# A change to a kernel

A Trainium2 kernel in raw Bass. Each change is traced through the code before it is run; then its result is given, and at the end why.

## The inputs

From the reference program:

~~~python
kernel_name = 'mk_perceiver_d1_seqx_r4_8ad4e3'
~~~

The reference program's inputs, by name, type and shape:

~~~text
x: float32 [16, 64, 512]
ctx_512: float32 [16, 1024, 128]
L0_xattn_Wq: float32 [2048, 512]
L0_xattn_w_kc_q: float32 [16, 128, 384]
L0_xattn_w_kc_kv: float32 [16, 128, 128]
L0_xattn_W_qr: float32 [16, 384, 64]
L0_xattn_W_kr: float32 [16, 128, 64]
L0_xattn_Wo: float32 [512, 2048]
L0_attn_w_qkv: float32 [2560, 512]
L0_attn_w_o: float32 [512, 2048]
L0_ffn_gate_weight: float32 [16, 512]
L0_ffn_expert_bias: float32 [16]
L0_ffn_gate_proj: float32 [16, 256, 512]
L0_ffn_up_proj: float32 [16, 256, 512]
L0_ffn_down_proj: float32 [16, 512, 256]
L0_ffn_shared_gate: float32 [256, 512]
L0_ffn_shared_up: float32 [256, 512]
L0_ffn_shared_down: float32 [512, 256]
~~~

## The kernel

This version passes the check below. Parts that the changes do not touch are left out, as marked.

~~~python
from contextlib import ExitStack
import numpy as np
import concourse.bass as bass
from concourse import mybir
F32 = mybir.dt.float32
F32R = mybir.dt.float32r
ALU = mybir.AluOpType
ACT = mybir.ActivationFunctionType
AX = mybir.AxisListType
P = 128
B, S, D = 16, 64, 512
T = B * S
NT = T // P
KC = D // P
EPS = 1e-5
BANK = 512
L, DC, H, R, CQ = 1024, 128, 16, 64, 384
# ... lines 18 to 22 left out
W_A = W_KQ + W_QR + W_Q
W_B = W_KR + W_KV + W_O
HQ, HKV, DH = 32, 4, 64
REP = HQ // HKV
# ... lines 27 to 32 left out
WCH = 5
# ... lines 34 to 41 left out
NE, TOPK, NG, TOPG, I = 16, 4, 4, 2, 256
GS = NE // NG
SCALING = 2.5
NIT = I // P
# ... lines 46 to 62 left out
def f32(ap):
    return ap.bitcast(F32)
# ... lines 65 to 68 left out
def rope_kv(pool, keep, b, j):
# ... lines 70 to 76 left out
    for half in range(2):
        dst = kt.rearrange("p (l h a two) -> p l h a two", h=2, a=quarter, two=2)[:, :, half]
        src = kv.rearrange("p (l h a two) -> p l h a two", h=2, a=quarter, two=2)[:, :, 1 - half]
# ... lines 80 to 84 left out
def build_queries(nc, ctx, sem, t, keep):
    x_d, w_pairs, qe_d = t["x"], t["w_pairs"], t["qe"]
    ident, F, h1T, eps_pow = keep["ident"], keep["F"], keep["h1T"], keep["eps_pow"]
    def sb(name, shape, dt=F32):
        return ctx.enter_context(nc.sbuf_tensor(name, shape, dt))
    XP = 4
    T_AT, C_AT = 4, 6
    raw = [sb(f"wraw{j}", [P, W_A + W_B]) for j in range(2)]
# ... lines 93 to 108 left out
    psT = ctx.enter_context(nc.psum_tensor("psT", [P, BANK], F32))
# ... lines 110 to 135 left out
    def _(sp):
        for a in range(XP):
            part = slice(a * NT // XP, (a + 1) * NT // XP)
            sp.dma_start(x_all[:, part, :], x_d[part].rearrange("t p c -> p t c")).then_inc(x_in[a], 16)
        for j in range(2):
            sp.dma_start(raw[j][:], w_pairs[j]).then_inc(w_in[j], 16)
        sp.dma_start(keep["rope_tab"], t["rope_x"]).then_inc(keep["tab_in"], 16)
        sp.dma_start(keep["kv_raw"], t["ctx"][0]).then_inc(keep["kv_in"], 16)
        sp.sem_inc(stage_out, 32)
        def step(p, j, more):
            if more:
                sp.wait_ge(c_mm, p + 1)
                sp.wait_ge(wB_ready, p + 1)
                sp.dma_start(raw[j][:], w_pairs[p + 2]).then_inc(w_in[j], 16)
# ... lines 150 to 167 left out
    def _(pool):
# ... lines 169 to 176 left out
        def split_low(j, q):
            pool.wait_ge(wB_hi, q + 1)
            pool.tensor_tensor(WB[j].lo, raw[j][:, W_A:], f32(WB[j].hi), ALU.subtract).then_inc(wB_ready, 1)
        pool.sem_inc(keep["rope_done"], 1)
# ... lines 181 to 193 left out
    def _(act):
        def split_high(j, n):
            act.wait_ge(w_in[j], 16 * n)
            act.copy(WB[j].hi, raw[j][:, W_A:]).then_inc(wB_hi, 1)
# ... lines 198 to 246 left out
    def _(dve):
        dve.sem_inc(e_free, 2)
        dve.sem_inc(f_free, 2)
# ... lines 250 to 256 left out
        def norm(tt):
            if tt >= 2:
                dve.wait_ge(h1_turned, tt - 1)
            dve.tensor_scalar(h[tt % 2][:], x_all[:, tt, :], mv[:, tt, 0:1], rstd[:, tt:tt + 1],
                              ALU.subtract, ALU.mult).then_inc(h1_made, 1)
        def fold_c(q):
            dve.wait_ge(c_hi, q + 1)
            dve.tensor_tensor(C.lo[:].rearrange("p k m -> p (k m)"), psC[:],
                              f32(C.hi[:].rearrange("p k m -> p (k m)")), ALU.subtract).then_inc(c_ready, 1)
# ... lines 266 to 268 left out
        for tt in range(NT):
            dve.wait_ge(h1_hi, tt + 1)
            dst = slice(tt * P, (tt + 1) * P)
            dve.tensor_tensor(h1T.lo[:, :, dst], (psE if tt % 2 else psQ)[:, 0, :].rearrange("p (k t) -> p k t", k=KC),
                              f32(h1T.hi[:, :, dst]), ALU.subtract).then_inc(h1_lo, 1)
# ... lines 274 to 277 left out
        def key_low(q):
# ... lines 279 to 281 left out
            dve.tensor_tensor(dst.lo[:, cols], psK[q % 2][:], f32(dst.hi[:, cols]),
                              ALU.subtract).then_inc(turned_free, 1)
        def step(p, ahead):
            for half in range(2):
                cols = slice(half * BANK, (half + 1) * BANK)
                dve.wait_ge(q_hi, 2 * p + half + 1)
                dve.tensor_tensor(Q.lo[:, cols], psQ[:, half], f32(Q.hi[:, cols]),
                                  ALU.subtract).then_inc(q_ready, 1)
# ... lines 290 to 292 left out
            for jj in range(2):
                for half in range(2):
                    bs = slice(half * B // 2, (half + 1) * B // 2)
                    dve.wait_ge(e_hi, 4 * p + 2 * jj + half + 1)
                    dve.tensor_tensor(stage_w[:, 1, bs, jj, :], psE[:, half].rearrange("p (b s) -> p b s", s=S),
                                      f32(stage_w[:, 0, bs, jj, :]), ALU.subtract).then_inc(e_free, 1)
# ... lines 299 to 302 left out
            for jj in range(2):
                dve.wait_ge(f_hi, 2 * p + jj + 1)
                dst = bass.ds(2 * p + jj, 1)
                dve.tensor_tensor(F.lo[:, dst, :], psF[:, jj:jj + 1], f32(F.hi[:, dst, :]),
                                  ALU.subtract).then_inc(f_free, 1)
# ... lines 308 to 313 left out
    def _(pe):
# ... lines 315 to 350 left out
        def step(p, j, ahead, n):
# ... lines 352 to 375 left out
            for jj in range(2):
                pe.wait_ge(f_free, 2 * p + jj + 1)
                kv, wo = W_KR + jj * DC, W_KR + W_KV + jj * D
                mm3(pe, psF[:, jj], WB[j].at(ALL, slice(kv, kv + DC)), WB[j].at(ALL, slice(wo, wo + D)),
# ... lines 380 to 394 left out
def turn_order(c, has_k):
    out = []
    for k in range(LT):
        out.append(("P", k))
        if c >= 2 and has_k and k in K_STEPS:
            out.append(("K", K_STEPS.index(k)))
        if k == R_STEP:
            out.append(("R", 0))
    return out
def turn_counts(has_k):
    at, split = {}, 0
    for c in range(HB):
        for what in turn_order(c, has_k):
            at[(c, *what)] = (len(at), split)
            split += what[0] != "R"
# ... lines 410 to 415 stand in the diff
    qe_d = t["qe"].rearrange("a b d p x -> b d a (p x)")
    def sb(name, shape, dt=F32):
        return ctx.enter_context(nc.sbuf_tensor(name, shape, dt))
# ... lines 419 to 428 left out
    XT, X1, HN = sb("x_tile", [P, D]), sb("x1_tile", [P, D]), sb("h2_tile", [P, D])
    H2 = sb("h2T_tile", [P, 2, D])
# ... lines 431 to 434 left out
    psS = [ctx.enter_context(nc.psum_tensor(f"psS{j}", [P, L], F32)) for j in range(2)]
    psT = [ctx.enter_context(nc.psum_tensor(f"psTr{j}", [P, BANK], F32)) for j in range(2)]
    psV = ctx.enter_context(nc.psum_tensor("psV", [P, BANK], F32))
    psX = ctx.enter_context(nc.psum_tensor("psX", [P, BANK], F32))
# ... lines 439 to 450 left out
    AT = {True: turn_counts(True), False: turn_counts(False)}
# ... lines 452 to 463 left out
    w_in, w_hi, w_ready = keep["wqkv_in"], keep["wqkv_hi"], keep["wqkv_ready"]
    block = ctx.enter_context(nc.Block())
    @block.sync
    def _(sp):
        for done in keep["cleared"]:
            sp.sem_clear(done)
# ... lines 470 to 474 left out
        def fill(r):
            sp.dma_start(t["xs_r"][r], t["zeros"]).then_inc(keep["fill_in"], 16)
        sp.wait_ge(stage_out, 32 * (NP + 1))
# ... lines 478 to 485 stand in the diff
                if not last:
                    sp.wait_ge(s_mm, RT * (HB * i + 3 + j))
                    load_qe(2 * i + 2 + j, j)
# ... lines 489 to 496 stand in the diff
        sp.wait_ge(turned, place(NT - 2, 2, "K", 1, True)[0])
        sp.wait_ge(kv_lo, B - 1)
# ... lines 499 to 503 left out
        for j in range(2):
            sp.wait_ge(w_ready, j + 1)
            sp.dma_start(keep["early"][j], t["w_qkv"][2 + j]).then_inc(w_in[2 + j], 16)
    @block.gpsimd
    def _(pool):
        pool.sem_inc(ct_lo, 1)
        def kv_low(b, j):
            pool.wait_ge(kv_hi, b + 1)
            pool.tensor_tensor(KV[j].lo.rearrange("p l d -> p (l d)"), kr[j],
                               f32(KV[j].hi.rearrange("p l d -> p (l d)")), ALU.subtract).then_inc(kv_lo, 1)
        def ctx_low(n, c):
            cols = (slice((c // 2) * H // 2, (c // 2 + 1) * H // 2), slice((c % 2) * S, (c % 2 + 1) * S))
            pool.wait_ge(ct_hi, n + 1)
            pool.tensor_tensor(CT.lo[:, cols[0], cols[1]], CX[:].rearrange("p (h s) -> p h s", s=S),
                               f32(CT.hi[:, cols[0], cols[1]]), ALU.subtract).then_inc(ct_lo, 1)
# ... lines 519 to 522 left out
        def iteration(i, first, last):
            for c in range(HB):
                n, j, hf, has_k, more = halves(i, c, last)
                if c == 3 and not first:
                    root(i - 1)
                if not (first and c == 0):
# ... lines 529 to 533 left out
                if c < 2 and not last:
                    if first:
# ... lines 536 to 544 left out
    def _(act):
        act.sem_inc(exp_done, 2)
        act.sem_inc(x1_out, 16)
        act.sem_inc(h2_out, 16)
# ... lines 549 to 575 left out
        def turned_k(slot, j, q, count):
            act.wait_ge(turned, count)
            act.copy(KT[j].hi[:, q * BANK:(q + 1) * BANK], psT[slot][:]).then_inc(turned_hi, 1)
# ... lines 579 to 581 left out
        def iteration(i, first, last):
            for c in range(HB):
                n, j, hf, has_k, more = halves(i, c, last)
                for k in range(LT):
                    g = place(i, c, "P", k, has_k)
                    slot = AT[has_k][(c, "P", k)][0] % 2
                    act.wait_ge(turned, g[0])
                    wait(act, pv_done, LT * n + k - PTN + 1 if k >= PTN else LT * n - LT + (LT - 2, LT - 1, LT - 3)[k] + 1)
                    act.copy(PT[k % PTN].hi[:], psT[slot][:]).then_inc(turned_hi, 1)
# ... lines 591 to 599 left out
                    if k == R_STEP:
                        g = place(i, c, "R", 0, has_k)
                        slot = AT[has_k][(c, "R", 0)][0] % 2
                        act.wait_ge(turned, g[0])
                        act.copy(RB[:], psT[slot][:]).then_inc(rows_made, 1)
# ... lines 605 to 621 left out
    def _(dve):
        dve.sem_inc(turned_free, 2)
        dve.sem_inc(cx_done, 1)
        dve.sem_inc(x1_made, 1)
        dve.sem_inc(h2_lo, 1)
# ... lines 627 to 630 left out
        def lo_part(hi_count, out, slot, hi):
            dve.wait_ge(turned_hi, hi_count)
            dve.tensor_tensor(out, psT[slot][:], f32(hi), ALU.subtract).then_inc(turned_free, 1)
# ... lines 634 to 641 left out
        def aggregate(tt):
            dve.wait_ge(ln2, 3 * tt + 1)
            dve.sem_inc(ln2_seen, 1)
# ... lines 645 to 648 left out
        def norm(tt):
            dve.wait_ge(rstd2, tt + 1)
            dve.tensor_scalar(HN[:], X1[:], mv[:, 0:1], rstd[:], ALU.subtract, ALU.mult).then_inc(h2_made, 1)
        def h2_low(tt):
            dve.wait_ge(h2_hi, tt + 1)
            dve.tensor_tensor(H2[:, 1, :].bitcast(F32R), psX[:], H2[:, 0, :], ALU.subtract).then_inc(h2_lo, 1)
        LN_STEPS = {(2, 4): residual, (2, 5): stats, (2, 6): aggregate, (2, 7): variance, (3, 0): norm}
        def wqkv_low(c):
            dve.wait_ge(w_hi, c + 1)
            dve.tensor_tensor(W[c].lo, keep["early"][c], f32(W[c].hi), ALU.subtract).then_inc(w_ready, 1)
# ... lines 659 to 690 left out
        for part in LN_STEPS.values():
# ... lines 692 to 694 left out
    def _(pe):
# ... lines 696 to 703 left out
        def turn(slot, src):
            for q in range(BANK // P):
                last = pe.transpose(psT[slot][:, q * P:(q + 1) * P], src(q), ident[:])
            last.then_inc(turned, 1)
        def turn_k(slot, j, at):
            turn(slot, lambda q: kr[j][:, (4 * at + q) * P:(4 * at + q + 1) * P])
# ... lines 710 to 741 left out
        def iteration(i, first, last):
            for c in range(HB):
                n, j, hf, has_k, more = halves(i, c, last)
                for k in range(LT):
# ... lines 746 to 748 left out
                    if k % 2 == 0 and more:
                        if k == 0 and c == 0:
                            pe.wait_ge(turned_free, FIRST + 2 if first else place(i - 1, 3, "K", 1, True)[2])
# ... lines 752 to 756 left out
                    if c >= 2 and has_k and k in K_STEPS:
                        q = K_STEPS.index(k)
# ... lines 759 to 764 left out
                    heads = HEADS_AT[c].get(k, ()) if c == 3 or not first else ()
# ... lines 766 to 774 left out
                    if not first and (c, k) == TURN_H2_AT:
# ... lines 776 to 778 left out
        tiles(pe, iteration)
        project(NT - 1, range(H // 4, H))
        turn_h2(NT - 1)
# ... lines 782 to 788 stand in the diff
        return ctx.enter_context(nc.sbuf_tensor(name, shape, dt))
    ws = keep["ws"]
    W = [Shared(ws, c * WSZ, (KC, BANK)) for c in range(WCH)]
# ... lines 792 to 798 stand in the diff
    mask_f, mask = sb("mask_f", [P, BANK]), ws[:, AT_CONST:AT_CONST + BANK]
    ident_r = ws[:, AT_CONST + BANK:AT_CONST + BANK + P]
    HT = [shaped(ws[:, AT_KV + j * HTZ:AT_KV + (j + 1) * HTZ], (2, KC, P)) for j in range(2)]
    QR = sb("q_terms", [P, 2, BANK])
    KR = sb("k_terms", [P, 2, HKV * DH])
    QN, KN = sb("q_rope", [P, BANK]), sb("k_rope", [P, HKV * DH])
    QB = [sb(f"qT{j}", [P, REP, 2, S]) for j in range(2)]
    KB = [sb(f"kTs{j}", [P, HKV, S]) for j in range(2)]
    VB = [Shared(ws, AT_VB + j * VBZ, (2, HKV, 2, DH)) for j in range(2)]
# ... lines 808 to 813 left out
    psS = [ctx.enter_context(nc.psum_tensor(f"psSs{j}", [P, REP, S], F32)) for j in range(2)]
    psP = ctx.enter_context(nc.psum_tensor("psP", [P, REP // 2, P], F32))
    psQ = ctx.enter_context(nc.psum_tensor("psQs", [P, BANK], F32))
    psK = ctx.enter_context(nc.psum_tensor("psK", [P, BANK], F32))
    psT, psTk = (ctx.enter_context(nc.psum_tensor(n, [P, BANK], F32)) for n in ("psTq", "psTk"))
    psO = ctx.enter_context(nc.psum_tensor("psO", [P, BANK], F32))
    w_in = keep["wqkv_in"]
    tab_in = sem("tabs_in")
    ht_in, w_hi, w_ready = keep["ht_in"], keep["wqkv_hi"], keep["wqkv_ready"]
# ... lines 823 to 831 left out
    ao_out = keep["ao_out"]
    def order_k(tt):
        return (HKV + 1) * tt
    def order_q(tt, g):
        return (HKV + 1) * tt + g + 1
    def halves(ap):
        return ap.rearrange("p (h two x) -> p h two x", two=2, x=DH // 2)
    def plan(i, v, last):
# ... lines 840 to 845 stand in the diff
        with eng.Fori(1, NT // 2 - 1) as i:
            for v in range(GI):
                step(i, v, False)
        for v in range(GI):
            step(NT // 2 - 1, v, True)
    block = ctx.enter_context(nc.Block())
    @block.sync
    def _(sp):
# ... lines 854 to 865 stand in the diff
                    sp.wait_ge(ao_out[j], 16 * HKV)
                for j in range(2):
                    sp.dma_start(keep["early"][j].rearrange("p k c -> p (k c)"),
                                 t["ao"][j].rearrange("p h x -> p (h x)")).then_inc(keep["a_in"][j], 16)
            if g == 1 and ahead(GI):
                sp.wait_ge(q_mm, u + 3)
                if isinstance(u, int) and u == 1:
                    sp.wait_ge(keep["h2_out"], 16 * NT + 16)
                sp.dma_start(f32(HT[v // HKV]).rearrange("p a k x -> p a (k x)"),
# ... lines 875 to 883 stand in the diff
                         AO[j][:].rearrange("p (a x) -> p a x", x=P)).then_inc(ao_out[j], 16)
        turns(sp, step)
        store(NGRP - 1, NT - 1, HKV - 1, 1)
    @block.gpsimd
    def _(pool):
# ... lines 889 to 910 left out
        def step(i, v, last):
            u, tt, g, ahead = plan(i, v, last)
            if ahead(3):
# ... lines 914 to 927 stand in the diff
            pool.wait_ge(wo_in[c], 16)
            pool.tensor_copy(WO[c].hi, wo_raw[c]).then_inc(wo_hi, 1)
        turns(pool, step)
    @block.scalar
    def _(act):
        def high(c):
            act.wait_ge(w_in[c], 16)
            act.copy(W[c].hi, raw[c]).then_inc(w_hi, 1)
        def turned(order, dst, n):
            act.wait_ge(t_mm, order + 1)
            src = (psT if n == REP else psTk)[:, 0:n * DH].rearrange("p (h b s) -> p h b s", b=2, s=S)
            for a in range(2):
                for b in range(2):
                    rows = slice(b * DH, (b + 1) * DH)
                    to = dst[rows, a:n:2, b, :] if n == REP else dst[rows, a:n:2, :]
                    act.copy(to, src[a * DH:(a + 1) * DH, :, b, :]).then_inc(t_out, 1)
# ... lines 944 to 948 left out
        def v_high(tt, dst):
            act.wait_ge(k_terms, 3 * tt + 3)
            wait(act, pv_mm, HKV * (tt - 1))
            for b in range(2):
                v = psK[b * S:(b + 1) * S, HKV * DH:].rearrange("p (g x) -> p g x", x=DH)
                for a in range(2):
                    act.copy(dst.hi[a * S:(a + 1) * S, b, :, a, :], v).then_inc(v_hi, 1)
        def attn_out(u, i, v):
            act.wait_ge(pv_mm, u + 1)
            wait(act, ao_out[v % 2], 16 * (GI // 2 * i + v // 2))
# ... lines 959 to 967 left out
        turned(order_k(0), KB[0], HKV)
# ... lines 969 to 971 left out
        def step(i, v, last):
            u, tt, g, ahead = plan(i, v, last)
            if g == 1 and ahead(3):
                v_high(tt + 1, VB[1 - v // HKV])
            if ahead(2):
                if g == 2:
                    turned(order_k(tt + 1), KB[1 - v // HKV], HKV)
                turned(order_q(tt + (g + 2) // HKV, (g + 2) % HKV), QB[v % 2], REP)
# ... lines 980 to 984 left out
            if isinstance(u, int) and u == 1:
                act.wait_ge(keep["h2_out"], 16 * NT + 16)
            if not (isinstance(u, int) and u == 0):
# ... lines 988 to 991 left out
    def _(dve):
        def terms(src, dst, rows, scaled, made):
            x, cs, sn = halves(src), halves(dst[:, 0]), halves(dst[:, 1])
# ... lines 995 to 1001 left out
        def terms_k(tt):
            dve.wait_ge(kv_mm, tt + 1)
            wait(dve, k_roped, tt)
            terms(psK[:, 0:HKV * DH], KR, HKV, 1, k_terms)
        def terms_q(u, src=psQ[:]):
# ... lines 1007 to 1009 left out
        def low(c):
            dve.wait_ge(w_hi, c + 1)
            dve.tensor_tensor(W[c].lo, raw[c], f32(W[c].hi), ALU.subtract).then_inc(w_ready, 1)
# ... lines 1013 to 1018 left out
        def v_low(tt, dst):
            dve.wait_ge(v_hi, 4 * tt + 4)
            for b in range(2):
                v = psK[b * S:(b + 1) * S, HKV * DH:].rearrange("p (g x) -> p g x", x=DH)
                for a in range(2):
                    rows = slice(a * S, (a + 1) * S)
                    dve.tensor_tensor(dst.lo[rows, b, :, a, :], v, f32(dst.hi[rows, b, :, a, :]),
                                      ALU.subtract).then_inc(v_lo, 1)
# ... lines 1027 to 1038 left out
        def step(i, v, last):
# ... lines 1040 to 1047 left out
            dve.tensor_tensor(PT[v % 2].lo[:], psP[:], f32(PT[v % 2].hi[:]), ALU.subtract).then_inc(p_lo, 1)
            if last and v - 2 in WO_SPLIT:
                c = WO_SPLIT.index(v - 2)
                dve.wait_ge(wo_hi, c + 1)
                dve.tensor_tensor(WO[c].lo, wo_raw[c], f32(WO[c].hi), ALU.subtract).then_inc(wo_lo, 1)
# ... lines 1053 to 1056 left out
            if last and v == GI - 1:
                dve.wait_ge(wo_hi, HQ // 2 // KC + 1)
                dve.tensor_tensor(AS.lo, a_first, f32(AS.hi), ALU.subtract).then_inc(wo_lo, 1)
        turns(dve, step)
    @block.tensor
    def _(pe):
        def product(tt, j, n, c, out, made):
            pe.wait_ge(w_ready, c + 1)
# ... lines 1065 to 1076 left out
        def turn(dst, src, n, made, count, before):
            pe.wait_ge(made, count)
            wait(pe, t_out, before)
            for q in range(n // 2):
                last = pe.transpose(dst[:, q * P:(q + 1) * P], src[:, q * P:(q + 1) * P], ident[:])
            last.then_inc(t_mm, 1)
        def turn_k(tt):
            turn(psTk, KN, HKV, k_roped, tt + 1, 4 * order_k(tt - 1) + 4)
# ... lines 1085 to 1102 left out
        def values(u, tt, g, j, v_of):
# ... lines 1104 to 1106 left out
            for b in range(2):
                tokens = slice(b * S, (b + 1) * S)
                v = tuple(part[:, b, g].rearrange("p a d -> p (a d)") for part in (v_of.hi, v_of.lo))
# ... lines 1110 to 1122 left out
        def step(i, v, last):
            u, tt, g, ahead = plan(i, v, last)
            g1, kt1 = (g + 1) % HKV, (v + 1) // HKV % 2
            t3, g3 = tt + (g + 3) // HKV, (g + 3) % HKV
            j3, n3 = (v + 3) // HKV % 2, i + 1 + (v + 3) // GI
            if ahead(3):
# ... lines 1129 to 1131 left out
                pe.wait_ge(w_ready, g3 + 2)
                pe.wait_ge(ht_in[j3], 16 * n3)
            for k in range(KC):
# ... lines 1135 to 1139 left out
                if ahead(1) and k == 0:
                    scores_mask(u + 1, tt + (g + 1) // HKV, g1, (v + 1) % 2)
                if ahead(1):
                    scores(g1, (v + 1) % 2, kt1, range(2 * k, 2 * k + 2))
            if ahead(2):
                if g == 2:
                    turn_k(tt + 1)
                turn_q(u + 2, tt + (g + 2) // HKV, (g + 2) % HKV)
            turn_probs(u, v % 2)
            if not (isinstance(u, int) and u == 0):
                values(u - 1, tt if g else tt - 1, (g - 1) % HKV, (v - 1) % 2, VB[(v - 1) // HKV % 2])
        turns(pe, step)
        values(NGRP - 1, NT - 1, HKV - 1, 1, VB[1])
SLOT = 2 * (2 * KC * I + NIT * D)
NSLOT = 5
# ... lines 1155 to 1164 stand in the diff
C_CNT = C_E + NE
C_STEP = C_CNT + NT
C_REAL = C_STEP + NE
C_END = C_REAL + NE
def _route_rows(bias):
    tri = (np.arange(NE)[None, :] < np.arange(NE)[:, None]).astype(np.float32)
    tri_g = (np.arange(NG)[None, :] < np.arange(NG)[:, None]).astype(np.float32)
    slot = np.arange(NE) % NSLOT
    step = np.where(np.arange(NE) == NE - 1, 0, np.where(slot == NSLOT - 1, 1 - NSLOT, 1)) * SLOT
# ... lines 1174 to 1177 left out
def build_moe(nc, ctx, sem, t, keep):
    ident, eps_pow = keep["ident"], keep["eps_pow"]
    a_in, fill_in = keep["a_in"], keep["fill_in"]
    nh = HQ // 2
    hh = nh // 2
    gu = 2 * KC * I
    wcol = gu + NIT * D
    def sb(name, shape, dt=F32):
        return ctx.enter_context(nc.sbuf_tensor(name, shape, dt))
    early, ahead = keep["early_all"], keep["ahead_all"]
    acc = sb("acc", [P, NT, D])
# ... lines 1189 to 1194 left out
    HN = sb("h3_rows", [P, HR, D])
# ... lines 1196 to 1230 left out
    pb = [ctx.enter_context(nc.psum_tensor(f"bank{j}", [P, BANK], F32)) for j in range(8)]
# ... lines 1232 to 1234 left out
    WO = [Shared(WS, c * WSZ, (KC, D)) for c in range(nh // KC)]
    a1 = 2 * nh * D
# ... lines 1237 to 1240 left out
    raw = [ahead[:, j * wcol:(j + 1) * wcol] for j in range(2)]
    shared = 3 * SLOT
    hd0 = 2 * SLOT
    Hd = [WS[:, hd0 + j * NIT * T:hd0 + (j + 1) * NIT * T].rearrange("p (i x) -> p i x", x=T) for j in range(2)]
# ... lines 1245 to 1247 left out
    XT = [tuple(part[:, j * KC:(j + 1) * KC, :] for part in (AS0.hi, AS0.lo)) for j in range(2)]
    ht = h3[1][:, KC - 1, :].rearrange("p (j a i x) -> p j a i x", j=2, a=2, i=NIT)
# ... lines 1250 to 1256 left out
    con_in, gate_in, raw_in = sem("con_in"), sem("gate_in3"), [sem(f"raw_in{j}") for j in range(2)]
    pool_in = [sem(f"pool_in{j}") for j in range(2)]
    a_hi, a_lo, proj_half = sem("a_hi"), sem("a_lo"), sem("proj_half")
    x2_made, ln3, ln3_seen, rstd3, h3_made = sem("x2_made"), sem("ln3"), sem("ln3_seen"), sem("rstd3"), sem("h3_made")
    h3_turned, h3_hi, h3_lo = sem("h3_turned"), sem("h3_hi"), sem("h3_lo")
    gate_hi, gate_lo, logit_mm, sig_made = sem("gate_hi"), sem("gate_lo"), sem("logit_mm"), sem("sig_made")
    route, sel_made, prefix_mm, pos_made = sem("route"), sem("sel_made"), sem("prefix_mm"), sem("pos_made")
# ... lines 1264 to 1270 stand in the diff
    x_in = [sem(f"xs_in{j}") for j in range(XR)]
    x_turned, xt_hi, xt_lo = sem("x_turned"), sem("xt_hi"), sem("xt_lo")
    g_mm, g_silu, g_prod = sem("g_mm"), sem("g_silu"), sem("g_prod")
# ... lines 1274 to 1277 left out
    M = 2 * NIT
    def turned_cols(tt):
        return slice(tt * P, (tt + 1) * P)
    block = ctx.enter_context(nc.Block())
    @block.sync
    def _(sp):
# ... lines 1284 to 1290 left out
        sp.dma_start(raw[0], t["w_exp"][0]).then_inc(raw_in[0], 16)
        sp.dma_start(raw[1], t["w_exp"][1]).then_inc(raw_in[1], 16)
        sp.dma_start(acc[:, NT // 2:, :], t["x1"][NT // 2:].rearrange("t p c -> p t c")).then_inc(x1_in[1], 16)
        for tt in range(2, NT):
            sp.wait_ge(a_lo, 2 * tt - 2)
            if tt == NT - 1:
                for j in range(2):
                    sp.wait_ge(keep["ao_out"][j], 16 * NGRP // 2)
            sp.dma_start(A[tt % 2], t["ao"][tt]).then_inc(a_in[tt % 2], 16)
            if tt == 4:
                sp.wait_ge(sh_lo, 1)
                sp.dma_start(raw[0], t["w_exp"][2]).then_inc(raw_in[0], 16)
# ... lines 1303 to 1305 left out
        def block_at(i):
            return sp.value_load(tab[0:1, 2 * NTILE + i:2 * NTILE + i + 1], min_val=0, max_val=NBLK - 1)
        def landed(i):
            sp.wait_ge(y_out[i % YR], 16 * (i // YR + 1))
            sp.sem_inc(y_landed, 1)
# ... lines 1311 to 1330 left out
    def _(pool):
        def ao_low(q):
            tt, hf = q // 2, q % 2
            pool.wait_ge(a_hi, q + 1)
            pool.tensor_tensor(AS[q][1], A[tt % 2][:, hf * hh:(hf + 1) * hh, :], f32(AS[q][0]),
                               ALU.subtract).then_inc(a_lo, 1)
# ... lines 1337 to 1341 left out
                pool.wait_ge(pos_made, tt + 1)
            pool.indirect_dma_start(rows, bass.IndirectOffsetOnAxis(ap=pos_i[:, tt, k:k + 1], axis=0),
                                    HN[:, tt % HR, :], None).then_inc(scattered[tt % HR], 16)
# ... lines 1345 to 1355 stand in the diff
        pool.wait_ge(fill_in, 16 * NBLK // NT)
        for tt in range(NT):
            root(tt)
# ... lines 1359 to 1367 left out
                scatter(tt - 2, 3)
        for tt in range(NT - 2, NT):
            for k in range(TOPK):
# ... lines 1371 to 1384 stand in the diff
                pool.wait_ge(d_mm, NT)
            else:
# ... lines 1387 to 1397 stand in the diff
            k, tt = g // NT, g % NT
            if tt == 0:
                e = NE - TOPK + k
                pool.wait_ge(y_landed, pool.value_load(cum_i[0:1, e:e + 1], min_val=1, max_val=NTILE + 1))
                pool.sem_inc(gather_free, 1)
# ... lines 1403 to 1409 left out
    def _(act):
# ... lines 1411 to 1421 left out
        act.sem_inc(a_hi, 1)
# ... lines 1423 to 1425 left out
        for tt in range(NT):
# ... lines 1427 to 1434 left out
            if tt == 1:
                act.wait_ge(raw_in[0], 16)
                act.wait_ge(proj_half, 1)
                act.copy(WS[:, shared:shared + wcol], raw[0]).then_inc(sh_hi, 1)
        h3_high(NT - 1)
        act.wait_ge(proj_half, 2 * NT)
        act.wait_ge(raw_in[1], 16)
        act.copy(WS[:, 0:wcol], raw[1]).then_inc(e0_hi, 1)
        sigmoid(NT - 1)
        for m in range(M):
            cols = slice(m // NIT * BANK, (m // NIT + 1) * BANK)
# ... lines 1446 to 1449 left out
            act.copy(Hd[0][:, m % NIT, cols], HF[m % 2]).then_inc(hid_hi, 1)
# ... lines 1451 to 1454 left out
        def silu(i):
            act.wait_ge(g_mm, i + 1)
            wait(act, g_prod, i - 1)
            act.activation(SG[i % 2][:, 0:I], psG[i % 2][:, 0:I], ACT.Silu).then_inc(g_silu, 1)
        def ht_high(i):
            act.wait_ge(h_turned, i + 1)
            wait(act, tile_done, i)
            act.copy(HT[i % 2][0], psHT[i % 2][:, 0:I].rearrange("p (k x) -> p k x", k=NIT)).then_inc(ht_hi, 1)
# ... lines 1463 to 1477 left out
    def _(dve):
# ... lines 1479 to 1486 left out
        def x2_stats(tt):
# ... lines 1488 to 1492 left out
            dve.sem_inc(ln3_seen, 1)
            dve.bn_stats(st[j][:], x2).then_inc(ln3, 1)
            dve.wait_ge(ln3, 3 * tt + 1)
            dve.sem_inc(ln3_seen, 1)
# ... lines 1497 to 1506 left out
        def h3_low(tt):
            dst = turned_cols(tt)
            dve.wait_ge(h3_hi, tt + 1)
            dve.tensor_tensor(h3[1][:, :, dst], psH[tt % 2][:].rearrange("p (k x) -> p k x", k=KC),
                              f32(h3[0][:, :, dst]), ALU.subtract).then_inc(h3_lo, 1)
# ... lines 1512 to 1554 left out
        def table_cols():
# ... lines 1556 to 1571 left out
            dve.sem_inc(cols_made, 1)
# ... lines 1573 to 1576 left out
        def sort_slots(step):
            big = [P, NT, TOPK, TOPK]
            src, dst = ((pos_all, pos_s), (cw, cw_s))[step > 5]
# ... lines 1580 to 1597 left out
        def hidden_low(m):
            cols = slice(m // NIT * BANK, (m // NIT + 1) * BANK)
            dve.wait_ge(hid_hi, m + 1)
            dve.tensor_tensor(Hd[1][:, m % NIT, cols], HF[m % 2], f32(Hd[0][:, m % NIT, cols]),
                              ALU.subtract).then_inc(hid_lo, 1)
        dve.sem_inc(tile_done, 1)
        dve.sem_inc(y_landed, 1)
        dve.wait_ge(gate_hi, 1)
        dve.tensor_tensor(gate.lo[:], gate_f[:], f32(gate.hi[:]), ALU.subtract).then_inc(gate_lo, 1)
        for j in range(2):
            dve.wait_ge(keep["ao_out"][j], 16 * NGRP // 2)
        free(dve.memset(seen[0][:], 0.0))
        dve.wait_ge(con_in, 64)
        for tt in range(NT):
# ... lines 1612 to 1622 left out
            if tt == 1:
                dve.wait_ge(sh_hi, 1)
                dve.tensor_tensor(WS[:, shared + wcol:shared + 2 * wcol], raw[0], f32(WS[:, shared:shared + wcol]),
                                  ALU.subtract).then_inc(sh_lo, 1)
        last = NT - 1
# ... lines 1628 to 1640 left out
        dve.tensor_tensor(WS[:, wcol:2 * wcol], raw[1], f32(WS[:, 0:wcol]), ALU.subtract).then_inc(e0_lo, 1)
# ... lines 1642 to 1649 left out
        def xt_low(i):
            dve.wait_ge(xt_hi, i + 1)
            dve.tensor_tensor(XT[i % 2][1], psXT[i % 2][:].rearrange("p (k x) -> p k x", k=KC), f32(XT[i % 2][0]),
                              ALU.subtract).then_inc(xt_lo, 1)
        def gated(i):
            dve.wait_ge(g_silu, i + 1)
            wait(dve, h_turned, i - 1)
            dve.tensor_tensor(HF[i % 2][:, 0:I], psG[i % 2][:, I:2 * I], SG[i % 2][:, 0:I], ALU.mult).then_inc(g_prod, 1)
        def ht_low(i):
            dve.wait_ge(ht_hi, i + 1)
            dve.tensor_tensor(HT[i % 2][1], psHT[i % 2][:, 0:I].rearrange("p (k x) -> p k x", k=NIT),
                              f32(HT[i % 2][0]), ALU.subtract).then_inc(ht_lo, 1)
# ... lines 1662 to 1683 left out
    def _(pe):
# ... lines 1685 to 1767 left out
        for tt in range(NT):
            if tt % (NT // 2) == 0:
                pe.wait_ge(hid_lo, (tt // (NT // 2) + 1) * NIT)
            wait(pe, acc_made, tt - 1)
            for k in range(NIT):
                cols = turned_cols(tt)
                last = mm3(pe, psD[tt % 2][:], (Hd[0][:, k, cols], Hd[1][:, k, cols]), shared_w(gu + k * D, D),
                           k == 0, k == NIT - 1)
# ... lines 1776 to 1778 left out
        def gate_up(i, off, ks):
# ... lines 1780 to 1784 left out
            for k in ks:
                w = tuple(WS[:, bass.ds(off + (part * wcol + k * 2 * I), 2 * I)] for part in range(2))
# ... lines 1787 to 1789 left out
        def turn_h(i):
            pe.wait_ge(g_prod, i + 1)
            wait(pe, ht_lo, i - 1)
            for k in range(NIT):
                last = pe.transpose(psHT[i % 2][:, k * P:(k + 1) * P], HF[i % 2][:, k * P:(k + 1) * P], ident[:])
            last.then_inc(h_turned, 1)
        def down(i, off):
# ... lines 1797 to 1800 left out
            for k in range(NIT):
                w = tuple(WS[:, bass.ds(off + (part * wcol + gu + k * D), D)] for part in range(2))
                last = mm3(pe, psD[i % 2][:], (HT[i % 2][0][:, k, :], HT[i % 2][1][:, k, :]), w, k == 0, k == NIT - 1)
            last.then_inc(tile_done, 1)
        before = None
        for i in range(NTILE):
            ready = pe.value_load(tab[0:1, i:i + 1], min_val=1, max_val=NE)
            off = pe.value_load(tab[0:1, NTILE + i:NTILE + i + 1], min_val=0, max_val=(NSLOT - 1) * SLOT)
            pe.wait_ge(w_ready, ready)
# ... lines 1810 to 1820 left out
def build(nc, t):
    outer = ExitStack()
    with outer:
        def sem(name):
            return outer.enter_context(nc.semaphore(name))
        first = ExitStack()
        def sem_first(name):
            keep["cleared"].append(first.enter_context(nc.semaphore(name)))
            return keep["cleared"][-1]
        ident = outer.enter_context(nc.sbuf_tensor("ident", [P, P], F32))
        eps_pow = outer.enter_context(nc.sbuf_tensor("eps_pow", [P, 1], F32))
        keep = {"ident": ident, "eps_pow": eps_pow, "cleared": []}
        early = outer.enter_context(nc.sbuf_tensor("early", [P, 4, LT * DC], F32))
        keep["ws"] = outer.enter_context(nc.sbuf_tensor("w_slots", [P, WS_ALL], F32R))
        keep["early_all"] = early[:].rearrange("p a x -> p (a x)")
        keep["early"] = [early[:, 2 * j:2 * j + 2].rearrange("p a (k c) -> p (a k) c", c=BANK) for j in range(2)]
        keep["kv_raw"], keep["kv_term"] = early[:, 0], early[:, 3]
        keep["rope_tab"] = early[:, 1].rearrange("p (a x) -> p a x", a=2)
        for name in ("tab_in", "kv_in", "rope_part", "rope_done", "fill_in", "stage_out", "qe_tail", "turned",
# ... lines 1840 to 1846 stand in the diff
            second = attn.enter_context(nc.sbuf_tensor("kv_rope_second", [P, LT * DC], F32))
            keep["kv_rope"] = [early[:, 2], second[:]]
# ... lines 1849 to 1856 stand in the diff
        keep["ahead"] = [ahead[:, c] for c in range(W_AHEAD)]
# ... lines 1858 to 1863 stand in the diff
    kq = w_kc_q.reshape(NP, 2, P, QT, P).transpose(0, 4, 1, 3, 2).reshape(NP, P, W_KQ)
    qr = W_qr.reshape(NP, 2, QT, P, R).transpose(0, 3, 1, 2, 4).reshape(NP, P, W_QR)
    wq = Wq.reshape(NP, 2, P, D).transpose(0, 2, 1, 3).reshape(NP, P, W_Q)
    kr = W_kr.transpose(0, 2, 1).reshape(NP, P, P)
    kv = w_kc_kv.reshape(NP, 2, P, DC).transpose(0, 2, 1, 3).reshape(NP, P, W_KV)
    wo = Wo.T.reshape(NP, 2, P, D).transpose(0, 2, 1, 3).reshape(NP, P, W_O)
# ... lines 1870 to 1885 left out
def kernel(x, ctx_512, L0_xattn_Wq, L0_xattn_w_kc_q, L0_xattn_w_kc_kv, L0_xattn_W_qr, L0_xattn_W_kr,
# ... lines 1887 to 1898 left out
    gu = np.stack([gates, ups], 1).reshape(NE + 1, 2, I, KC, P).transpose(0, 4, 3, 1, 2)
    dn = downs.reshape(NE + 1, D, NIT, P).transpose(0, 3, 2, 1)
    arrays = {
        "x": A(x).reshape(NT, P, D),
# ... lines 1903 to 1915 left out
        "zeros": np.zeros((NT, P, D), np.float32),
        "w_exp": np.concatenate([gu.reshape(NE + 1, P, 2 * KC * I), dn.reshape(NE + 1, P, NIT * D)], 2),
# ... lines 1918 to 1920 left out
    t = {n: nc.dram_tensor(n, a.shape, F32, kind="ExternalInput").ap() for n, a in arrays.items()}
    t["out"] = nc.dram_tensor("out", (NT, P, D), F32, kind="ExternalOutput").ap()
    t["qe"] = nc.dram_tensor("qe", (2, B, P, NP, 2 * S), F32).ap()
    t["x1"] = nc.dram_tensor("x1", (NT, P, D), F32).ap()
# ... lines 1925 to 1930 stand in the diff
    return r.results[0]["out"].reshape(B, S, D)
~~~

## The check

Each version is built for the chip and then run in the instruction-level simulator with its race detector on. The run must end, and the outputs must be finite and agree with the reference within bounds. A version can fail by a data race, a semaphore race, a deadlock, NaN or inf, wrong values, a read of memory that it has not written, or a refusal by the build. The simulator fills memory that was never written with NaN and refuses most reads of bytes that still belong to an earlier tile.

## Change 1, to the kernel above

~~~diff
--- before.py
+++ after.py
@@ -410,6 +410,7 @@
     return at
 TURNS, SPLITS = len(turn_counts(True)), sum(w[1] != "R" for w in turn_counts(True))
 FIRST = 4
+FILLS = 3
 def build_cross(nc, ctx, sem, t, keep):
     ident, F, eps_pow = keep["ident"], keep["F"], keep["eps_pow"]
     kv_d, x_d, x1_d, h2_d = t["ctx"], t["x"], t["x1"], t["h2T"]
@@ -478,8 +479,9 @@
         load_qe(1, 1)
         sp.dma_start(XT[:], x_d[0]).then_inc(xt_in, 16)
         def iteration(i, first, last):
+            if not (first or last):
+                fill(FILLS * i - FILLS)
             if not last:
-                fill(2 * i)
                 for j in range(2):
                     load_kv(2 * i + 2 + j)
             for j in range(2):
@@ -489,8 +491,8 @@
                 if j == 0 and not first:
                     sp.wait_ge(x1_made, i + 1)
                     sp.dma_start(XT[:], x_d[i]).then_inc(xt_in, 16)
-            if not last:
-                fill(2 * i + 1)
+                if not (first or last):
+                    fill(FILLS * i - FILLS + 1 + j)
         tiles(sp, iteration)
         sp.wait_ge(rope_done, B + 1)
         sp.dma_start(keep["early"][0], t["w_qkv"][0]).then_inc(keep["wqkv_in"][0], 16)
@@ -782,7 +784,9 @@
 NGRP = NT * HKV
 GI = 2 * HKV
 WO_SPLIT = (2, 3, 4, 5)
-WO_STEPS = (2, 4, 6, 7)
+WO_STEPS = (0, 1, 2, 3)
+PIECES, PIECE = 3, KC * BANK // 2
+PRE_FIRST, PRE_STEP, NPRE = 7, 2, NT - 3
 def build_self(nc, ctx, sem, t, keep):
     ident, wo_in = keep["ident"], keep["wo_in"]
     def sb(name, shape, dt=F32):
@@ -792,7 +796,11 @@
     a_first = keep["early_all"][:, 0:HQ // 4 * P].rearrange("p (h x) -> p h x", x=P)
     raw = keep["early"] + keep["early"] + keep["ahead"][:1]
     tab = sb("rope_s_tab", [P, 2, 3, DH // 2])
-    wo_raw = keep["ahead"] + [sb("wo_last", [P, KC, BANK])[:]]
+    wo_raw = [sb("wo_first", [P, KC, BANK])[:]] + keep["ahead"]
+    sets = [a.rearrange("p k x -> p (k x)") for a in keep["ahead"]]
+    p_raw, p_high = ([a[:, j * PIECE:(j + 1) * PIECE] for a in sets] for j in range(2))
+    p_in, p_out = keep["pre_in"], keep["pre_out"]
+    pre_seen, pre_hi, pre_lo = sem("pre_seen"), sem("pre_hi"), sem("pre_lo")
     WO = [Shared(ws, c * WSZ, (KC, D)) for c in range(HQ // 2 // KC)]
     AS = Shared(ws, AT_A, (HQ // 4, P))
     wo_hi, wo_lo = sem("wo_hi"), sem("wo_lo")
@@ -840,6 +848,14 @@
         def ahead(k):
             return not last or v + k < GI
         return GI * i + v, 2 * i + v // HKV, v % HKV, ahead
+    def group(i, v):
+        return 2 * i - 1 + v // HKV
+    def has_group(i, v, last):
+        return not last and not (isinstance(i, int) and v < HKV)
+    def has_before(i, v):
+        return not (isinstance(i, int) and i == 0) and not (i_last(i) and v >= HKV)
+    def i_last(i):
+        return isinstance(i, int) and i == NT // 2 - 1
     def turns(eng, step):
         for v in range(GI):
             step(0, v, False)
@@ -854,12 +870,15 @@
         sp.dma_start(tab[:], t["rope_s"]).then_inc(tab_in, 16)
         sp.dma_start(mask_f[:], t["mask"]).then_inc(tab_in, 16)
         sp.dma_start(raw[4], t["w_qkv"][4]).then_inc(w_in[4], 16)
+        for done in keep["cleared_later"]:
+            sp.sem_clear(done)
         def step(i, v, last):
             u, tt, g, ahead = plan(i, v, last)
-            if isinstance(u, int) and u in WO_STEPS:
-                c = WO_STEPS.index(u)
-                if c == 0:
-                    sp.wait_ge(w_ready, WCH)
+            pre_moves(i, v, last)
+            if last and v in WO_STEPS:
+                c = WO_STEPS.index(v)
+                if c:
+                    sp.wait_ge(p_out[c - 1], 32 * NPRE)
                 sp.dma_start(wo_raw[c], t["w_o"][:, c * KC:(c + 1) * KC, :]).then_inc(wo_in[c], 16)
             if last and v == 2:
                 for j in range(2):
@@ -875,9 +894,22 @@
                              t["h2T"][tt + 2]).then_inc(ht_in[v // HKV], 16)
             if not (isinstance(u, int) and u == 0):
                 store(u - 1, tt if g else tt - 1, (g - 1) % HKV, (v - 1) % 2)
-            if g == 2 and not last and not isinstance(i, int):
-                r = 2 * NT - 4 + 2 * i + v // HKV
-                sp.dma_start(t["xs_r"][r], t["zeros"]).then_inc(keep["fill_in"], 16)
+        def pre_moves(i, v, last):
+            g = v % HKV
+            if g < PIECES and has_before(i, v):
+                m = group(i, v) - 1
+                sp.wait_ge(pre_lo, PIECES * m + g + 1)
+                for part, src in enumerate((p_high[g], p_raw[g])):
+                    sp.dma_start(t["w_pre"][m, part, g], src).then_inc(p_out[g], 16)
+            if g >= 1 and has_group(i, v, last):
+                m = group(i, v)
+                if isinstance(i, int):
+                    if v == HKV + 1:
+                        sp.wait_ge(w_ready, WCH)
+                else:
+                    sp.wait_ge(p_out[g - 1], 32 * m)
+                sp.dma_start(p_raw[g - 1], t["w_exp"][PRE_STEP * m + PRE_FIRST + 1, :, (g - 1) * PIECE:g * PIECE]).then_inc(
+                    p_in[g - 1], 16)
         def store(u, tt, g, j):
             sp.wait_ge(ao_made, u + 1)
             sp.dma_start(t["ao"][tt, :, g * KC:(g + 1) * KC, :],
@@ -914,14 +946,29 @@
                 if g == 1:
                     rope_k(tt + 1)
                 rope_q(u + 3, tt + (g + 3) // HKV, (g + 3) % HKV)
+            if g == 3 and has_group(i, v, last):
+                pre_low(group(i, v), 0)
+            if g < 2 and has_before(i, v):
+                pre_low(group(i, v) - 1, g + 1)
             if ahead(1):
                 norm(u + 1, (v + 1) % 2)
+            if g >= 2 and has_group(i, v, last):
+                pre_high(group(i, v), g - 2)
+            if g == 0 and has_before(i, v):
+                pre_high(group(i, v) - 1, 2)
             if last and v in WO_SPLIT:
                 wo_high(WO_SPLIT.index(v))
             if last and v == GI - 2:
                 pool.wait_ge(q_mm, NGRP)
                 pool.wait_ge(keep["a_in"][0], 16)
                 pool.tensor_copy(AS.hi, a_first).then_inc(wo_hi, 1)
+        def pre_high(m, j):
+            pool.wait_ge(p_in[j], 16 * m + 16)
+            pool.sem_inc(pre_seen, 1)
+            pool.tensor_copy(p_high[j].bitcast(F32R), p_raw[j]).then_inc(pre_hi, 1)
+        def pre_low(m, j):
+            pool.wait_ge(pre_hi, PIECES * m + j + 1)
+            pool.tensor_tensor(p_raw[j].bitcast(F32R), p_raw[j], p_high[j], ALU.subtract).then_inc(pre_lo, 1)
         def wo_high(c):
             pool.wait_ge(kv_mm, NT)
             pool.wait_ge(q_mm, NGRP - HKV + c)
@@ -1155,10 +1202,13 @@
 NTILE = NT * TOPK + NE - 1
 DUMMY = 2 * NT
 NBLK = NE * NT + DUMMY
-assert NBLK // NT == 2 * NT - 2 + 2 * (NT // 2 - 2)
+assert NBLK // NT == FILLS * (NT - 2)
 XR, YR, HR = 4, 3, 3
 SORT_AT = 8
 ON_WAY = 3
+WHOLE = tuple(PRE_FIRST + PRE_STEP * m for m in range(NPRE))
+SPLIT = tuple(e for e in range(1, NE) if e not in WHOLE)
+assert WHOLE[-1] == NE - 1 and PIECES * PIECE == 2 * KC * I + NIT * D
 C_BIAS, C_TRI, C_TRIG, C_DIAG = 0, NE, NE + NE * NE, NE + NE * NE + NG * NG
 C_K = C_DIAG + GS * GS
 C_E = C_K + TOPK
@@ -1264,7 +1314,7 @@
     scattered, slot_free = [sem(f"scattered{j}") for j in range(HR)], sem("slot_free")
     cols_made, row_mm, table_made = sem("cols_made"), sem("row_mm"), sem("table_made")
     sh_hi, sh_lo, e0_hi, e0_lo = sem("sh_hi"), sem("sh_lo"), sem("e0_hi"), sem("e0_lo")
-    pool_hi, w_ready = sem("pool_hi"), sem("w_ready")
+    pool_hi, w_ready, whole_in = sem("pool_hi"), sem("w_ready"), sem("whole_in")
     a_mm, silu_made, prod_made, hid_hi, hid_lo = (
         sem(n) for n in ("a_mm", "silu_made", "prod_made", "hid_hi", "hid_lo"))
     d_mm, acc_made = sem("d_mm"), sem("acc_made")
@@ -1345,11 +1395,19 @@
         def slot(e):
             at = e % NSLOT * SLOT
             return WS[:, at:at + wcol], WS[:, at + wcol:at + 2 * wcol]
-        def expert_low(e):
-            pool.tensor_tensor(slot(e)[1], raw[(e + 1) % 2], f32(slot(e)[0]), ALU.subtract).then_inc(w_ready, 1)
-        def expert_load(e):
-            pool.wait_ge(w_ready, e - 1)
-            pool.dma_start(raw[(e + 1) % 2], t["w_exp"][e + 1]).then_inc(pool_in[e % 2], 16)
+        def expert_low(e, j):
+            pool.tensor_tensor(slot(e)[1], raw[j % 2], f32(slot(e)[0]), ALU.subtract).then_inc(w_ready, 1)
+        def expert_load(j):
+            pool.wait_ge(w_ready, SPLIT[j - 2] + 1 if j >= 2 else 1)
+            pool.dma_start(raw[j % 2], t["w_exp"][SPLIT[j] + 1]).then_inc(pool_in[j % 2], 16)
+        def whole_load(e):
+            for part in range(2):
+                pool.dma_start(f32(slot(e)[part]).rearrange("p (s c) -> p s c", s=PIECES),
+                               t["w_pre"][WHOLE.index(e), part].rearrange("s p c -> p s c")).then_inc(whole_in, 16)
+        def whole_ready(e):
+            pool.wait_ge(w_ready, e)
+            pool.wait_ge(whole_in, 32 * (WHOLE.index(e) + 1))
+            pool.sem_inc(w_ready, 1)
         pool.sem_inc(a_lo, 1)
         ao_low(1)
         ao_low(2)
@@ -1371,14 +1429,19 @@
                 scatter(tt, k)
         pool.wait_ge(e0_lo, 1)
         pool.sem_inc(w_ready, 1)
-        expert_load(2)
+        expert_load(1)
         for e in range(1, NE):
             if e == NSLOT:
                 pool.wait_ge(table_made, 2)
-            if e == 1:
-                pool.wait_ge(raw_in[0], 32)
-            else:
-                pool.wait_ge(pool_in[e % 2], 16 * (e // 2))
+            if e in SPLIT:
+                j = SPLIT.index(e)
+                if j == 0:
+                    pool.wait_ge(raw_in[0], 32)
+                else:
+                    pool.wait_ge(pool_in[j % 2], 16 * ((j + 1) // 2))
+            if e == WHOLE[0]:
+                for j in range(PIECES):
+                    pool.wait_ge(keep["pre_out"][j], 32 * NPRE)
             if e == 1:
                 pool.wait_ge(proj_half, 2 * NT)
             elif e < NSLOT:
@@ -1387,11 +1450,17 @@
                 pool.wait_ge(tile_done, pool.value_load(cum_i[0:1, e - NSLOT:e - NSLOT + 1], min_val=1,
                                                         max_val=NTILE + 1))
             pool.sem_inc(slot_free, 1)
-            pool.tensor_copy(slot(e)[0], raw[(e + 1) % 2]).then_inc(pool_hi, 1)
-            pool.wait_ge(pool_hi, e)
-            expert_low(e)
-            if e + 2 < NE:
-                expert_load(e + 2)
+            if e in WHOLE:
+                whole_load(e)
+                continue
+            pool.tensor_copy(slot(e)[0], raw[j % 2]).then_inc(pool_hi, 1)
+            if e - 1 in WHOLE:
+                whole_ready(e - 1)
+            pool.wait_ge(pool_hi, j + 1)
+            expert_low(e, j)
+            if j + 2 < len(SPLIT):
+                expert_load(j + 2)
+        whole_ready(NE - 1)
         pool.wait_ge(w_ready, NE)
         pool.wait_ge(sorted_made, 1)
         for g in range(NT * TOPK):
@@ -1840,7 +1909,7 @@
                      "turned_hi", "turned_free", "x1_out", "h2_out", "wqkv_hi", "wqkv_ready"):
             keep[name] = sem(name)
         for name, n in (("qe_in", 2), ("ht_in", 2), ("wqkv_in", HQ // REP + 1), ("wo_in", W_AHEAD + 1), ("a_in", 2),
-                        ("ao_out", 2)):
+                        ("ao_out", 2), ("pre_in", 3), ("pre_out", 3)):
             keep[name] = [sem(f"{name}{j}") for j in range(n)]
         with ExitStack() as attn:
             keep["F"] = Shared(keep["ws"], AT_F, (H, D))
@@ -1849,8 +1918,13 @@
             with ExitStack() as ctx:
                 keep["h1T"] = Shared(keep["ws"], AT_QE, (KC, T))
                 build_queries(nc, ctx, sem_first, t, keep)
+            keep["cleared_later"] = []
+            second_sems = ExitStack()
+            def sem_second(name):
+                keep["cleared_later"].append(second_sems.enter_context(nc.semaphore(name)))
+                return keep["cleared_later"][-1]
             with ExitStack() as ctx:
-                build_cross(nc, ctx, sem, t, keep)
+                build_cross(nc, ctx, sem_second, t, keep)
         first.close()
         ahead = outer.enter_context(nc.sbuf_tensor("w_ahead", [P, W_AHEAD, KC, BANK], F32))
         keep["ahead_all"] = ahead[:].rearrange("p c k x -> p (c k x)")
@@ -1858,6 +1932,7 @@
         keep["gate_f"] = outer.enter_context(nc.sbuf_tensor("gate_f", [P, KC, NE], F32))
         with ExitStack() as ctx:
             build_self(nc, ctx, sem, t, keep)
+        second_sems.close()
         with ExitStack() as ctx:
             build_moe(nc, ctx, sem, t, keep)
 def _pack_pairs(w_kc_q, W_qr, Wq, W_kr, w_kc_kv, Wo):
@@ -1925,6 +2000,7 @@
     t["h2T"] = nc.dram_tensor("h2T", (NT, P, 2, D), F32).ap()
     t["ao"] = nc.dram_tensor("ao", (NT, P, HQ // 2, P), F32).ap()
     t["xs"] = nc.dram_tensor("xs", (NBLK, P, D), F32).ap()
+    t["w_pre"] = nc.dram_tensor("w_pre", (NPRE, 2, PIECES, P, PIECE), F32).ap()
     t["xs_r"] = t["xs"].rearrange("(r b) p c -> r b p c", b=NT)
     build(nc, t)
     r = run(nc, [arrays], core_ids=[0])
~~~

### Trace

1. The hunks in order.
 - FILLS = 3. The cross-attention sync loop moves `fill` to three per middle iteration.
 - build_self: WO_STEPS becomes (0,1,2,3) of the last iteration. wo_raw is reordered as a new `wo_first` plus the `ahead` buffers. `sets`, p_raw, p_high and semaphores pre_seen, pre_hi, pre_lo are new.
 - Sync queue: clears `cleared_later`, adds `pre_moves`, drops the old fills.
 - Pool queue: adds pre_high and pre_low.
 - build_moe: WHOLE and SPLIT experts, `whole_in`, loads from the DRAM tensor `w_pre`.
 - build: pre_in and pre_out, `second_sems` closed after build_self. DRAM `w_pre` is added.

2. Fills. B=16, S=64, T=1024, NT=8, NE=16. NBLK = 16*8+16 = 144, NBLK//NT = 18, and FILLS*(NT-2) = 18, so the assertion holds. For middle i=1..6, `fill(3i-3)`, then `FILLS * i - FILLS + 1 + j` gives 3i-2 and 3i-1. Are rows 0..17 each filled once? i=1 gives 0,1,2 and i=6 gives 15,16,17, provided `tiles` runs first=0, middle 1..NT-2, last=NT-1. `project(NT - 1, ...)` after it and `place(NT - 2, 2, "K", 1, True)` agree with that. The indentation of the second fill puts it inside `for j`, so two per iteration. Pool in build_moe waits `fill_in, 16 * NBLK // NT` = 288 = 18*16. It closes.

3. Group indices. `group(i, v)` = 2i-1+v//4; NT//2 = 4, so i runs 0, 1..2, 3. has_group is false for last and for i=0, v<4. Groups: i=0, v 4..7 gives 0; i=1 gives 1 and 2; i=2 gives 3 and 4. NPRE = 5, so all five are started. has_before: i=0 false; i=1 and 2 true; i=3 only v<4. Group m-1 values: i=1, v<4 gives 0, v>=4 gives 1; i=2 gives 2, 3; i=3, v<4 gives 4. All five finish.
 `i_last(i)` is nested in the function, and for a Fori register `isinstance(i, int)` is false, giving a plain Python bool. At i=3, group = 5, m=4.

4. Piece sizes. KC=4, BANK=512, so PIECE=1024. gu = 2*4*256 = 2048, plus NIT*D = 1024, gives 3072 = 3*1024. Each ahead set has 2048 columns, so p_raw is columns 0..1023 and p_high 1024..2047. W_AHEAD is on an omitted line, but the old WO_STEPS had four entries with wo_raw = ahead + one, which makes it 3. The use of `raw` with two wcol slices (6144 = 3*2048) agrees. Three sets suit PIECES.
 WHOLE = 7,9,11,13,15, so WHOLE[-1] = 15 = NE-1. Rows loaded are e+1 = 8..16 of NE+1 = 17, within bounds.

5. Sync and Pool order, piece j of group m. Sync loads piece 0 at g=1, piece 1 at g=2, piece 2 at g=3. Pool runs pre_high(0) at g=2, pre_low(0) and then pre_high(1) at g=3, next group's g=0: pre_low(1), pre_high(2); g=1: pre_low(2). pre_hi order is therefore 0,1,2, and pre_low waits `PIECES*m+j+1`, exactly its own count. pre_lo order 0,1,2 also matches `PIECES * m + g + 1`.
 Sync stores at g=0: piece 0 of m-1; g=1: piece 1; g=2: piece 2. At g=0 it waits for pre_lo piece 0, done by Pool at the prior g=3. At g=1 it waits for pre_lo piece 1, done by Pool at g=0; at g=2 for piece 2, done by Pool at g=1. Could Sync waiting on Pool's slower step lock Pool? Pool at step v needs p_in issued by Sync in the previous step, and Sync's store of u-1 needs ao_made earlier than Pool's lead of u+3. No cycle shows: pre_high(0) at g=2 needs the Sync load at g=1, which precedes in program order.

6. Reload of a piece: at g=1, `sp.wait_ge(p_out[0], 32*m)` for group m, where piece 0 of group m-1 was stored at g=0 with 2*16. m stores of 32 have been issued, and the wait covers them, so p_raw[0] is not overwritten while being read. p_in reaches 16*(m+1) per piece; pre_high waits `16*m+16`. p_high overwrite at group m comes after p_in of m, which follows p_out of 32*m. That order is transitive through Sync.
 For g=2: store of piece 2 (previous), then load of piece 1, whose p_out wait concerns the g=1 store. For g=3: piece 2, stored at g=2. Closed.

7. First load at i=0: v=5 waits `w_ready, WCH` before writing ahead[0]. Only raw[4], which is ahead[0], held W data; its low part is the last reader, and w_ready 5 covers WCH. v=6, 7 load ahead[1] and ahead[2] later on the same queue. Could Sync at v=5 stall on w_ready? The product for g3 requires `w_ready, g3+2`, up to 5 by early steps, so it is already needed.

8. Fori semaphores. Increments inside the loop count monotonically with register waits `32 * m` and `16*m+16`, where m = 2i-1+const. At middle iterations that is register arithmetic, as with `2 * tt` elsewhere. `t["w_pre"][m, part, g]` and `t["w_exp"][2*m+8, :, cols]` index DRAM with an expression; `t["xs_r"][r]` and `t["h2T"][tt+2]` do so already.
 In `pre_low`, output p_raw and input p_raw coincide elementwise, on Pool, legal. `pre_high` carries a Pool sem_inc of pre_seen after the wait, which nothing printed waits on.

9. Clearing. `cleared_later` receives every semaphore that build_cross makes through sem_second. Sync clears them in build_self, after the preceding Block has ended. Are any still used afterwards? Names crossing the phases live in keep: h2_out, x1_out, fill_in, turned and others come from `sem`. second_sems closes after build_self, so build_self itself does not reuse them, and their numbers reach build_moe as zero. Could a cross DMA increment one late? xt_in is consumed by waits; qe_in and fill_in are kept. x1_out and h2_out are kept.
 The first.close() comes after build_cross, so build_self's own semaphores can reuse first ones cleared by cross's Sync, unchanged.

10. wo stage. WO_STEPS 0: `wo_first`, a fresh buffer, at last v=0. v=1..3 wait `p_out[v-1], 32*5=160`. Is the store of piece g of group 4 issued before? pre_moves runs at the top of the step: at v=0 piece 0 is stored, v=1 waits for p_out[0] after. v=2 waits p_out[1], stored v=1; v=3 waits p_out[2], stored v=2. All satisfied. wo_high occurs at v=2..5 and waits wo_in[c], loaded at v=0..3. Dve WO_SPLIT at v-2 follows, unchanged. W_AHEAD+1 = 4 entries fit.

11. MoE raw buffers: `raw` in build_moe aliases ahead, columns 0..6143. It reuses all sets: `sp.dma_start(raw[0], t["w_exp"][0])` at lines near 1290. Must ahead[0..2] be free, that is, WO low done? Before, ahead[0..2] were wo_raw[0..2]; now wo_raw[1..3], with chunk 3 the latest. Dve's low of c=3 is at last v=7, in build_self, and a Block end precedes build_moe. The p_out stores completed before the wo loads. Closed.

12. SPLIT = 1,2,3,4,5,6,8,10,12,14 (10 entries). Row e+1 loads. raw[1] held row 1 (expert 0); raw[0] row 2 (expert 1, j=0, sync raw_in[0] reaching 32). expert_load(1): waits w_ready 1, loads expert 2 into raw[1], pool_in[1]=16. e=2, j=1: waits 16*1, right. expert_load(2) at e=1: waits SPLIT[0]+1=2, raw[0], pool_in[0]=16; e=3, j=2: 16*(3//2)=16. j=3: 16*2=32, pool_in[1] second. Good. j=9: 16*5, pool_in[1] has loads 1,3,5,7,9 = 80. Good.
 pool_hi: j+1 per split, right.

13. w_ready order: e0 gives 1; e=1..6 bring it to 7. e=7 is whole: whole_load, continue. e=8: copy, then whole_ready(7): waits w_ready 7 and whole_in 32, inc to 8; expert_low(8) gives 9. expert_load(j+2) for j=6 waits SPLIT[6]+1=9. Right. Finally whole_ready(15): w_ready 15, whole_in 160, inc to 16.
 whole_in is shared: the wait 32*(k+1) occurs before the next whole_load is issued (e=9 follows e=8), so no mixing of fills. Both DMAs of one expert must land to reach 32.

14. Does the whole load's destination slot stay free? e=7 uses slot 2, which passes the tile_done wait at e>=NSLOT, then `slot_free` inc. SLOT 2 holds hd0, covered at e<=4 by `pool.wait_ge(d_mm, NT)`. The Pool DMA copies F32 to F32 via `f32(slot)`, 3072 columns split s=3; source [3,P,1024] rearranged to p s c. Matching. The F32R question: p_high and p_raw were rounded through F32R bitcast outputs before storing, so PE reads rounded data; later matmul dtype check concerns DMA-written F32R in slots, and the write is F32 type like HT's `f32(HT[...])` load from t["h2T"], which is also consumed as F32R. Values: part 0 high, part 1 low, matching slot order.

15. w_pre's write-read order: Pool waits `pre_out[j] >= 160` before the first whole load. pre_out is not cleared. DRAM ordered.

16. Space: wo_last is replaced by wo_first of equal size; no SBUF growth. Semaphores grow by pre_seen, pre_hi, pre_lo, six keep ones and whole_in, ten in all; build_cross's now return before build_moe, which lowers the MoE peak, but build_self's peak rises by nine, with cross's still held as before. The total cannot be formed.

17. Forecast: indices, counts and waits agree throughout. The riskiest access is the reuse of p_raw by the next group's load, closed by `sp.wait_ge(p_out[g - 1], 32 * m)`. Residual doubt lies with a semaphore race at `cleared_later` and the semaphore peak. A pass is expected.

Verdict before the run: it passes the check (chance of passing: 71 in 100).

### Result

The version passed the check. It also gave the right result on a Trainium2 chip.

## Why change 1 passed

A near version failed with a semaphore race:

~~~text
SemaphoreRace: Pool (I-9428) increments semaphore 254:w_ready from 13 to 14 and is not ordered after PE (I-16455)'s wait for it >= 13, which can be met by Pool (I-9400) (incremented it to 13) and also by this update: on hardware the wait may pass after either.
~~~

From that version to this one:

~~~diff
--- before.py
+++ after.py
@@ -1406,4 +1406,5 @@
                                t["w_pre"][WHOLE.index(e), part].rearrange("s p c -> p s c")).then_inc(whole_in, 16)
         def whole_ready(e):
+            pool.wait_ge(w_ready, e)
             pool.wait_ge(whole_in, 32 * (WHOLE.index(e) + 1))
             pool.sem_inc(w_ready, 1)
~~~

The change interleaves two kinds of increment of `w_ready` on the Pool queue; before it, the only plain one came ahead of every `expert_low`. `expert_low(e, j)` increments it when its `tensor_tensor` finishes; `whole_ready(e)` uses `pool.sem_inc(w_ready, 1)`, which is not attached to that arithmetic. Something must hold the plain increment until the earlier engine increment has landed, or until the wait for the lower count has passed. That line is `pool.wait_ge(w_ready, e)`.

The near version lacked only it. SPLIT is 1, 2, 3, 4, 5, 6, 8, 10, 12, 14. After experts 6, 8 and 10, `expert_load(j + 2)` waits for `SPLIT[j - 2] + 1` (7, 9, 11), so the earlier `expert_low` was already ordered. At expert 12, j is 8 and `j + 2 < len(SPLIT)` is 10 < 10, so no load and no wait follow. `whole_ready(13)` then waited only for `whole_in` at 128. By the counts I-9400 is `expert_low(12)`, taking the count to 13, and I-9428 the plain increment to 14; PE's wait for 13 could be met by either. By the same count expert 14 had the gap before `whole_ready(15)` (not run).

The deciding rule comes from the message: where two increments of one counter are unordered, and the later one is not ordered after the wait for the lower count either, that wait may pass after either. The added wait orders the second increment after the first. The PSUM page of the Trainium skill agrees that an increment on a sequencer instruction does not signal completion of earlier engine work.

The trace in hindsight. The forecast was right. Step 13 decided it: it ran "whole_ready(7): waits w_ready 7" and ended at 16, and these counts recount correctly, as does `whole_in` 160. It did not ask what the wait excludes, nor see that `expert_load` stops after expert 10. Step 17 named the `p_raw` reload as riskiest; the near run points to `whole_ready` instead. Steps 2 and 9 lean partly on left-out lines (`tiles`, the cross waits). The pass settles the open doubts of steps 16 and 17 for the simulator and the build: the semaphore peak and the clears of `cleared_later`. The chip run gave the right result but does not prove every order.

To carry over. When a change mixes plain `sem_inc` with increments attached to engine work on one counter, check that each plain increment is ordered after the earlier increments, as by a wait for the exact prior count, or after the waits for lower counts that it could meet. Check the last trips too, where a conditional load that supplied that wait is skipped.
